# A change to a kernel

A Trainium2 kernel in raw Bass. Each change is traced through the code before it is run; then its result is given, and at the end why.

## The inputs

The reference program's inputs, by name, type and shape:

~~~text
L0_attn_x: float32 [8, 256, 128]
L0_attn_Wq: float32 [128, 1024]
L0_attn_Wk: float32 [128, 1024]
L0_attn_Wv: float32 [128, 256]
L0_attn_Wo: float32 [256, 128]
L0_attn_Wg: float32 [128, 8]
L0_attn_bg: float32 [8]
L0_attn_Wog: float32 [128, 256]
L0_ffn_weight: float32 [128, 128]
L0_ffn_bias: float32 [128]
L1_attn_q_w: float32 [128, 128]
L1_attn_q_b: float32 [128]
L1_attn_k_w: float32 [128, 128]
L1_attn_k_b: float32 [128]
L1_attn_v_w: float32 [128, 128]
L1_attn_v_b: float32 [128]
L1_attn_o_w: float32 [128, 128]
L1_attn_o_b: float32 [128]
L1_ffn_router_w: float32 [128, 16]
L1_ffn_wg_r: float32 [16, 128, 32]
L1_ffn_wu_r: float32 [16, 128, 32]
L1_ffn_wd_r: float32 [16, 32, 128]
L1_ffn_wg_s: float32 [2, 128, 64]
L1_ffn_wu_s: float32 [2, 128, 64]
L1_ffn_wd_s: float32 [2, 64, 128]
~~~

## The kernel

This version passes the check below. Parts that the changes do not touch are left out, as marked.

~~~python
from contextlib import ExitStack
import concourse.bass as bass
from concourse import mybir
ALU = mybir.AluOpType
ACT = mybir.ActivationFunctionType
AX = mybir.AxisListType
F32 = mybir.dt.float32
BF16 = mybir.dt.bfloat16
U32 = mybir.dt.uint32
RMAX = bass.bass_isa.ReduceOp.max
P = 128
B, S, D = 8, 256, 128
C = S // P
H, DV = 8, 32
# ... lines 15 to 17 left out
NH, HD = 16, 8
QG = 4
NE, ME = 16, 32
# ... lines 21 to 26 stand in the diff
    import numpy as np
    beta, thr = np.float32(0.95), np.float32(1.0)
    def spikes(cur):
# ... lines 30 to 46 left out
def wait_apart(eng, semaphore, value, met):
    value = value if isinstance(value, int) else eng.to_reg(value)
    eng.wait_ge(*met)
    eng.wait_ge(semaphore, value)
class Chain:
    def __init__(self, eng, sem, index, per):
        self.eng, self.sem, self.index, self.per, self.k = eng, sem, index, per, 0
    def link(self, ins):
        self.k += 1
        ins.then_inc(self.sem, 1)
    def meet(self):
        self.eng.wait_ge(self.sem, self.index * self.per + self.k)
    def __call__(self, ins, met=None):
        self.link(ins)
        value = self.index * self.per + self.k
        if met is None:
            self.eng.wait_ge(self.sem, value)
        else:
            wait_apart(self.eng, self.sem, value, met)
    def end(self):
        assert self.k == self.per, f"{self.k} links, {self.per} counted on"
def fused_layers(nc, a, out):
    x_dram = a["x"].rearrange("b (c p) d -> b p c d", p=P)
    out_dram = out.rearrange("b (c p) d -> b p c d", p=P)
    with ExitStack() as ctx:
        def sb(name, shape, dt=F32):
            return ctx.enter_context(nc.sbuf_tensor(name, shape, dt))
# ... lines 74 to 84 left out
        vb_r, ob_r = rows[:, H + D:H + 2 * D], rows[:, H + 2 * D:H + 3 * D]
        ident, later, upto = cst[:, 0:P], cst[:, P:2 * P], cst[:, 2 * P:3 * P]
        gmask = cst[:, 3 * P:3 * P + 4]
        rev = cst[:, 3 * P + 4:3 * P + 4 + NE]
        head_of = cst[:, 3 * P + 4 + NE:3 * P + 4 + NE + H]
        esel = cst[0:3 * NE, 3 * P + 4 + NE + H:]
        identb = sb("identb", [P, P], BF16)
# ... lines 92 to 94 left out
        wfT = sb("wfT", [P, D], BF16)
        half = sb("half", [P, 2])
        xa = sb("xa", [P, B * C, D])
# ... lines 98 to 100 left out
        lp = sb("lp", [P, B * C, P], BF16)
# ... lines 102 to 105 left out
        wq_t = sb("wq_t", [P, 2, D])
        q8 = sb("q8", [P, B * C, D], BF16)
        xs = sb("xs", [P, 2, C, D]); xT = sb("xT", [P, 2, S])
# ... lines 109 to 114 left out
        rs = sb("rs", [P, C, D]); bn = sb("bn", [P, C, 6]); mv = sb("mv", [P, C, 2]); rstd = sb("rstd", [P, 2, C])
        qy = sb("qy", [P, C, D]); q8T = sb("q8T", [P, S], BF16)
        fb = sb("fb", [P, C, D], BF16)
        x2T = sb("x2T", [P, S]); cur = sb("cur", [P, 3, S])
        n1 = sb("n1", [P, 3, S], BF16); n2 = sb("n2", [P, 3, S], BF16)
        qn = sb("qn", [P, 2, S], BF16); kn = sb("kn", [P, S], BF16); km = sb("km", [P, 2, QG, S], BF16)
        va = sb("va", [P, 2, C, NH, 32])
        ee = sb("ee", [P, 2, 4, C, S])
        tq = sb("tq", [P, QG, C * 4, 32]); rd = sb("rd", [P, QG, C * 4]); on = sb("on", [P, C * 4, QG, HD])
        aT = sb("aT", [P, S])
        arA = sb("arA", [P, C, D]); abn = sb("abn", [P, C, 6]); amv = sb("amv", [P, C, 2]); ars = sb("ars", [P, 2, C])
# ... lines 126 to 132 stand in the diff
        yo = sb("yo", [P, 2, C, D])
        bank = [ctx.enter_context(nc.psum_tensor(f"bank{i}", [P, 512], F32)) for i in range(8)]
        two = [bank[0], bank[2]]
        wqk_in = sem("wqk_in"); w_in = sem("w_in"); w2_in = sem("w2_in"); c_in = sem("c_in"); cst_in = sem("cst_in")
        x0_in = [sem("x0_in_first"), sem("x0_in_second")]; x0T_ps = sem("x0T_ps"); x0T_sb = sem("x0T_sb"); z_ps = sem("z_ps"); z_sb = sem("z_sb")
        am_ps = sem("am_ps"); am_sb = sem("am_sb"); gate = sem("gate"); la_sb = sem("la_sb"); setup = sem("setup")
        half_sb = sem("half_sb")
# ... lines 140 to 148 left out
        q8_sb = sem("q8_sb"); q8T_ps = sem("q8T_ps"); q8T_sb = sem("q8T_sb"); f_ps = sem("f_ps"); f_rd = sem("f_rd")
        x2_sb = sem("x2_sb"); x2T_ps = sem("x2T_ps"); x2T_sb = sem("x2T_sb"); qk_ps = sem("qk_ps"); qk_sb = sem("qk_sb")
        vv_ps = sem("vv_ps"); vv_sb = sem("vv_sb"); qk_n = sem("qk_n"); km_sb = sem("km_sb"); va_sb = sem("va_sb"); xo_sb = sem("xo_sb")
        sc_ps = sem("sc_ps"); e_sb = sem("e_sb"); pv_ps = sem("pv_ps"); tr_sb = sem("tr_sb"); aT_sb = sem("aT_sb")
        w_ps = sem("w_ps"); w_rd = sem("w_rd"); x3_sb = sem("x3_sb"); x3T_ps = sem("x3T_ps"); x3T_sb = sem("x3T_sb")
        lg_ps = sem("lg_ps"); lg_rd = sem("lg_rd"); lge = sem("lge"); cmb_sb = sem("cmb_sb"); cT_ps = sem("cT_ps")
        cT_sb = sem("cT_sb"); cB_ps = sem("cB_ps"); cB_sb = sem("cB_sb"); up_ps = sem("up_ps"); th_sb = sem("th_sb")
        hb_sb = sem("hb_sb"); hc_sb = sem("hc_sb"); dn_ps = sem("dn_ps"); dn_rd = sem("dn_rd"); yo_sb = sem("yo_sb")
        out_done = sem("out_done"); yo_free = sem("yo_free")
        amv_sb = sem("amv_sb"); ars_sb = sem("ars_sb"); cmv_sb = sem("cmv_sb"); crs_sb = sem("crs_sb")
        dmv_sb = sem("dmv_sb"); drs_sb = sem("drs_sb")
        k_q = sem("k_q"); k_a = sem("k_a"); k_lif = sem("k_lif"); k_n = sem("k_n"); k_c = sem("k_c")
        k_top = sem("k_top"); k_up = sem("k_up"); k_d = sem("k_d")
        c3_sb = sem("c3_sb"); k_c3 = sem("k_c3"); k_pa = sem("k_pa"); k_pc = sem("k_pc"); k_pd = sem("k_pd"); k_fin = sem("k_fin")
        def xg(k):
            return gT[:, 0].rearrange("p h t -> p (h t)")[:, k * B * C * D // 2:(k + 1) * B * C * D // 2].rearrange("p (n d) -> p n d", d=D)
# ... lines 165 to 171 left out
        def steps(eng, body):
# ... lines 173 to 176 left out
                body(m * 2, 0)
                body(m * 2 + 1, 1)
            for i in range(B - 2, B + 2):
                body(i, i % 2)
# ... lines 181 to 187 stand in the diff
            return True, True, True, True
        @block.sync
        def _(sp):
            sp.dma_start(cst[:], a["cst"]).then_inc(cst_in, 16)
            for k in range(2):
                sp.dma_start(xg(k), x_dram[k * B // 2:(k + 1) * B // 2].rearrange("b p c d -> p (b c) d")).then_inc(x0_in[k], 16)
                if k == 0:
                    sp.dma_start(wvg[:], a["wvg"]).then_inc(c_in, 16)
            sp.dma_start(rows[:], a["rows"]).then_inc(c_in, 16)
            for dst, name in ((wqkvo, "wqkvo"), (cols, "cols"), (wr, "wr"), (wup, "wup"), (wdn, "wdn")):
                sp.dma_start(dst[:], a[name]).then_inc(w2_in, 16)
            def load(b, par, p1, p2):
                if p2:
                    sp.wait_ge(r1_sb, b - 1)
                sp.dma_start(xs[:, par], x_dram[bass.ds(b, 1)].rearrange("a p c d -> p (a c) d")).then_inc(x_in[par], 16)
            batches(sp, load)
            def store(b, par, p1, p2):
                sp.wait_ge(yo_sb, b + 1)
                sp.dma_start(out_dram[bass.ds(b, 1)].rearrange("a p c d -> p (a c) d"), yo[:, par]).then_inc(out_done, 16)
# ... lines 207 to 211 left out
        def _(pe):
# ... lines 213 to 228 left out
            pe.wait_ge(c_in, 32)
# ... lines 230 to 360 left out
            def score(i, par, g):
                if g == 0:
                    pe.wait_ge(km_sb, i + 1)
                for half_ in range(2):
                    n = i * 8 + 2 * g + half_ - 1
                    if not (isinstance(n, int) and n < 1):
                        pe.wait_ge(e_sb, n)
                    score_half(i, par, g, half_)
            def values(i, par, g):
                if g == 0:
                    pe.wait_ge(va_sb, i + 1)
                pe.wait_ge(e_sb, i * 8 + 2 * g + 2)
                if g == 2:
                    pe.wait_ge(tr_sb, i * 2 + 1)
                if g == 0 and not (isinstance(i, int) and i < 1):
                    pe.wait_ge(tr_sb, i * 2)
                for c in range(C):
                    for q in range(4):
                        ins = nc.tensor.matmul(bank[4][32 * q:32 * q + 32, (g % 2) * S:(g % 2 + 1) * S],
                                               va[:, par, c, 4 * q + g, :], ee[:, g % 2, q, c, :],
                                               start=(c == 0), stop=(c == C - 1), skip_group_check=True)
                ins.then_inc(pv_ps, 1)
            def step(i, par):
                ahead, core, behind, experts = parts(i)
                aa, cc, mm = i + 1, i - 1, i - 2
                def up(k):
                    bk = up_bank(i, k)
                    for n in range(2):
                        ins = nc.tensor.matmul(bank[bk][:, n * S:(n + 1) * S], wup[:, k, n, :], x3T[:, par, :], start=True, stop=True)
                    ins.then_inc(up_ps, 1)
                def spread(k):
                    for n in range(2):
                        ins = nc.tensor.matmul(bank[6][:, n * S:(n + 1) * S], eselb[:, (2 * k + n) * P:(2 * k + n + 1) * P],
                                               cT[:], start=True, stop=True)
                    ins.then_inc(cB_ps, 1)
                if core:
# ... lines 397 to 404 stand in the diff
                    else:
                        pe.wait_ge(q8_sb, 3)
                        pe.wait_ge(vv_sb, aa)
                    if behind and not (isinstance(i, int) and i < 2):
                        pe.wait_ge(lg_rd, cc)
                    bt = bank[5][:, 0:P].bitcast(BF16)
                    for c in range(C):
# ... lines 412 to 439 stand in the diff
                        pe.wait_ge(f_rd, aa + 1)
                    else:
                        pe.wait_ge(vv_sb, B)
                        pe.wait_ge(lg_rd, cc)
                    for c in range(C):
                        ins = nc.tensor.matmul(bank[5][:, c * P:(c + 1) * P], aT[:, c * P:(c + 1) * P], wqkvo[:, 3, :],
# ... lines 446 to 456 stand in the diff
                        pe.wait_ge(w_rd, cc + 1)
                    for c in range(C):
                        ins = nc.tensor.transpose(bank[5][:, c * P:(c + 1) * P], arA[:, c, :], ident)
                    ins.then_inc(x2T_ps, 1)
                if core:
                    score(i, par, 2)
                if ahead:
                    pe.wait_ge(x2T_sb, aa + 1)
                    for n in range(2):
                        ins = nc.tensor.matmul(bank[5][:, n * S:(n + 1) * S], wqkvo[:, n, :], x2T[:], start=True, stop=True)
                    ins.then_inc(qk_ps, 1)
# ... lines 468 to 484 stand in the diff
                    if ahead:
                        pe.wait_ge(vv_sb, aa + 1)
                    for c in range(C):
                        ins = nc.tensor.transpose(bank[5][:, c * P:(c + 1) * P], crA[:, 1 - par, c, :], ident)
# ... lines 489 to 495 stand in the diff
                    for c in range(C):
                        ins = nc.tensor.matmul(bank[5][:, c * NE:(c + 1) * NE], x3T[:, 1 - par, c * P:(c + 1) * P], wr[:],
# ... lines 498 to 504 stand in the diff
                                pe.wait_ge(hc_sb, mm * (NBLK - 1) + k)
                            src = hc if k else hb
                            ins = nc.tensor.matmul(bank[6][:, c * P:(c + 1) * P], src[:, k, c * P:(c + 1) * P], wdn[:, k, :],
                                                   start=(k == 0), stop=(k == NBLK - 1))
# ... lines 509 to 511 left out
        def _(act):
# ... lines 513 to 533 left out
            nc.scalar.activation(lz[:, 2], lz[:, 1], ACT.Exp, scale=-1.0).then_inc(act_one, 1)
# ... lines 535 to 541 left out
            def attn(b, par, p1, p2):
# ... lines 543 to 570 left out
                nc.scalar.activation(el[:], bank[7][:, 0:256].rearrange("p (g t) -> p g t", g=G2), ACT.Exp).then_inc(we_sb, 1)
# ... lines 572 to 577 left out
            def exps(i, par, g):
                n = i * 4 + g - 1
                if not (isinstance(n, int) and n < 1):
                    act.wait_ge(pv_ps, n)
                for h_ in range(2):
                    act.wait_ge(sc_ps, i * 8 + 2 * g + h_ + 1)
                    for q in (2 * h_, 2 * h_ + 1):
                        ins = nc.scalar.activation(ee[:, g % 2, q], bank[q][:, :].rearrange("p (c t) -> p c t", c=C),
                                                   ACT.Exp, scale=1.0 / (STEPS * STEPS * float(HD) ** 0.5))
                    ins.then_inc(e_sb, 1)
            def step(i, par):
                ahead, core, behind, experts = parts(i)
                aa, cc, mm = i + 1, i - 1, i - 2
                def tanh(k, bk):
                    act.wait_ge(up_ps, mm * NBLK + k + 1)
                    if k >= 2:
                        act.wait_ge(hb_sb, mm * NBLK + k - 1)
                    nc.scalar.activation(th[:, k % 2], bank[bk][:, 0:S], ACT.Tanh, scale=0.5).then_inc(th_sb, 1)
                def spread(k):
                    act.wait_ge(cB_ps, mm * 2 + k + 1)
                    nc.scalar.activation(cB[:, 2 * k:2 * k + 2], bank[6][:, :].rearrange("p (n t) -> p n t", n=2),
                                         ACT.Copy).then_inc(cB_sb, 1)
                if core:
                    exps(i, par, 0)
                if experts:
                    tanh(0, up_bank(i, 0))
                if ahead:
                    act.wait_ge(q8T_ps, aa + 1)
                    if not (isinstance(i, int) and i < 0):
# ... lines 607 to 621 stand in the diff
                        act.wait_ge(vv_ps, aa)
                    nc.scalar.activation(x2T[:], bank[5][:, 0:S], ACT.Copy).then_inc(x2T_sb, 1)
                if core:
                    exps(i, par, 2)
                if ahead:
                    act.wait_ge(qk_ps, aa + 1)
                    if not (isinstance(i, int) and i < 0):
                        act.wait_ge(qk_n, aa)
                    for n in range(2):
# ... lines 631 to 636 stand in the diff
                    act.wait_ge(x3T_ps, cc + 1)
                    nc.scalar.activation(x3T[:, 1 - par], bank[5][:, 0:S], ACT.Copy).then_inc(x3T_sb, 1)
                if core:
                    exps(i, par, 3)
                if ahead:
                    act.wait_ge(qk_n, aa + 1)
                    if not (isinstance(aa, int) and aa < 2):
                        act.wait_ge(pv_ps, aa * 4 - 4)
                    for g in range(QG):
# ... lines 646 to 653 stand in the diff
            nc.gpsimd.memset(half[:], -0.5).then_inc(half_sb, 1)
            nc.gpsimd.memset(va[:], 0.0).then_inc(half_sb, 1)
            gp.wait_ge(half_sb, 2)
            nc.gpsimd.memset(va[:, :, :, :, HD:HD + 1], float(STEPS)).then_inc(half_sb, 1)
            gp.wait_ge(half_sb, 3)
            def take_xT(b, par, p1, p2):
                if p2:
                    wait_apart(gp, s_ps, b * 2 - 2, (half_sb, 3))
                nc.gpsimd.tensor_copy(xT[:, par, :], xTa[:, bass.ds(b, 1), :].rearrange("p a t -> p (a t)")).then_inc(xT_sb, 1)
            gp.wait_ge(x0T_sb, 1)
            take_xT(0, 0, False, False)
            gp.wait_ge(wmax, 1)
            nc.gpsimd.partition_all_reduce(sw[:, 1:2], sw[:, 0:1], P, RMAX).then_inc(wmax_all, 1)
            gp.wait_ge(la_sb, 1)
            def rsqrt(var, tmp, dst, chain, done):
                chain(nc.gpsimd.tensor_scalar(tmp, var, EPS, None, ALU.add))
                nc.gpsimd.tensor_tensor(dst, tmp, half[:, 0:C], ALU.pow).then_inc(done, 1)
            def norm1(b):
                wait_apart(gp, mv_sb, b + 1, (half_sb, 3))
                ch = Chain(gp, c_pow, b, 1)
                rsqrt(mv[:, :, 1], rstd[:, 0], rstd[:, 1], ch, rstd_sb)
                ch.end()
            def attn(b, par, p1, p2):
                if p1:
                    take_xT(b, par, p1, p2)
                    gp.wait_ge(we_ps, b)
                nc.gpsimd.tensor_copy(laB[:].rearrange("p (h v) -> p h v", h=H),
                                      la[:, bass.ds(b * 2 + 1, 1), :].rearrange("p a h -> p (a h)").unsqueeze(2)
                                      .to_broadcast([P, H, DV])).then_inc(laB_sb, 1)
                if p1:
                    norm1(b - 1)
                gp.wait_ge(we_sb, b + 1)
                gp.wait_ge(v_sb, b + 1)
                if p1:
                    gp.wait_ge(st_ps, b)
                nc.gpsimd.tensor_tensor(vw[:].rearrange("p (h v) -> p h v", h=H),
                                        vs[:, par, 0, :].rearrange("p (h v) -> p h v", h=H),
                                        wv[:].unsqueeze(2).to_broadcast([P, H, DV]), ALU.mult).then_inc(vw_sb, 1)
            batches(gp, attn)
            norm1(B - 1)
            gp.wait_ge(xmax, 1)
            nc.gpsimd.partition_all_reduce(sx[:, 1:2], sx[:, 0:1], P, RMAX).then_inc(xmax_all, 1)
            def step(i, par):
                ahead, core, behind, experts = parts(i)
                aa, cc, mm = i + 1, i - 1, i - 2
                def weigh(k):
# ... lines 700 to 728 stand in the diff
                    ch(nc.gpsimd.tensor_scalar(drs[:, 0], dmv[:, :, 1], EPS, None, ALU.add))
                    ch(nc.gpsimd.tensor_tensor(drs[:, 1], drs[:, 0], half[:, 0:C], ALU.pow), met=(half_sb, 3))
                    ch.end()
                    wait_apart(gp, yo_free, mm + 1, (half_sb, 3))
                    for c in range(C):
                        ins = nc.gpsimd.tensor_scalar(yo[:, par, c:c + 1, :], drA[:, c:c + 1, :], dmv[:, c, 0:1], drs[:, 1, c:c + 1],
                                                      ALU.subtract, ALU.mult)
                    ins.then_inc(yo_sb, 1)
            steps(gp, step)
        @block.vector
        def _(dve):
            V = nc.vector
            def quantize(ch, src, scale, y, m, dst):
                ch(V.tensor_scalar(y, src, scale, FP8_MAX, ALU.mult, ALU.min))
                ch(V.tensor_scalar(m.bitcast(U32), y.bitcast(U32), 0x7F800000, None, ALU.bitwise_and))
                ch(V.tensor_scalar(m, m, 2.0 ** -6, 1.5 * 2.0 ** 20, ALU.max, ALU.mult))
                ch(V.scalar_tensor_tensor(y, y, -FP8_MAX, m, ALU.max, ALU.add))
                return V.tensor_tensor(dst, y, m, ALU.subtract)
            def scale_of(ch, s):
                ch(V.tensor_scalar(s[:, 0:1], s[:, 1:2], 1e-12, None, ALU.max))
                ch(V.reciprocal(s[:, 1:2], s[:, 0:1]))
                ch(V.tensor_scalar(s[:, 2:3], s[:, 1:2], FP8_MAX, FP8_MAX, ALU.mult, ALU.min))
                ch(V.reciprocal(s[:, 3:4], s[:, 2:3]))
            one = Chain(dve, dve_one, 0, 100)
            dve.wait_ge(cst_in, 16)
            V.tensor_copy(eselb[:], esel)
            V.tensor_scalar(shut[:], later, -1e30, None, ALU.mult)
            V.tensor_copy(oneh[:], head_of.unsqueeze(2).to_broadcast([P, H, P]))
            V.tensor_copy(identb[:], ident).then_inc(setup, 1)
            one(V.memset(lp[:], 0.0))
            dve.wait_ge(c_in, 32)
            dve.wait_ge(z_ps, 1)
            V.tensor_tensor(lz[:, 0], bank[7][:, 0:B * C * H].rearrange("p (n h) -> p n h", h=H),
                            bg_r.unsqueeze(1).to_broadcast([P, B * C, H]), ALU.add).then_inc(z_sb, 1)
            dve.wait_ge(w_in, 16 * 3)
            one(V.tensor_scalar(wo[:], wo[:], 0.5, None, ALU.mult))
            V.tensor_reduce(sw[:, 0:1], ffw[:], AX.X, ALU.max, apply_absolute_value=True).then_inc(wmax, 1)
            dve.wait_ge(gate, 1)
            V.scalar_tensor_tensor(la[:], lz[:, 3], -1.0, lz[:, 1], ALU.mult, ALU.subtract).then_inc(la_sb, 1)
# ... lines 768 to 773 left out
            V.tensor_copy(lp[:, :, 2 * H:3 * H], cum[:, 1]).then_inc(lp_sb, 1)
# ... lines 775 to 777 left out
            V.tensor_scalar(lnT[:, B:2 * B, :], bt, -1.0, None, ALU.mult).then_inc(lpT2_sb, 1)
# ... lines 779 to 783 left out
            V.tensor_scalar(wdn[:, 0, :], wdn[:, 0, :], 0.5, None, ALU.mult).then_inc(wf_sb, 1)
            def stats(ch, r, bnb, mvb, mv_done):
                for c in range(C):
                    ins = V.bn_stats(bnb[:, c, :], r[:, c, :])
                ch(ins, met=(c_in, 32))
                for c in range(C):
                    ins = V.bn_aggr(mvb[:, c, :], bnb[:, c, :])
                ins.then_inc(mv_done, 1)
# ... lines 792 to 796 left out
            def gate_out(b):
# ... lines 798 to 806 left out
                V.scalar_tensor_tensor(oT[:, :, P:S], ogt[:, :, P:S], 1.0, t1[:], ALU.add, ALU.mult).then_inc(oT_sb, 1)
# ... lines 808 to 816 left out
            def normal(b, ch):
                ch(scaled(rs, mv, rstd, rstd_sb, b, lambda c: xa[:, bass.ds(b * 2 + c, 1), :]))
                ch.link(V.tensor_reduce(amax[:, bass.ds(b, 1)], xa[:, bass.ds(b * 2, 2), :], AX.XY, ALU.max,
                                        apply_absolute_value=True))
                ch.end()
            def attn(b, par, p1, p2):
# ... lines 823 to 825 left out
                for c in range(C):
                    dve.wait_ge(s_ps, b * 2 + c + 1)
                    dve.wait_ge(d_sb, b * 2 + c + 1)
                    for k in range(2):
                        ins = V.tensor_tensor(pp[:, c, 4 * k:4 * k + 4, :], bank[k][:, :].rearrange("p (h t) -> p h t", h=4),
                                              dd[:, c, 4 * k:4 * k + 4, :], ALU.mult)
# ... lines 832 to 838 left out
            V.tensor_reduce(sx[:, 0:1], amax[:, 0:B], AX.X, ALU.max).then_inc(xmax, 1)
            dve.wait_ge(xmax_all, 1)
            scale_of(one, sx)
            one(V.tensor_tensor(scl[:], sx[:, 3:4], sw[:, 3:4], ALU.mult))
            dve.wait_ge(half_sb, 3)
            thr = lif_thresholds()
            def quant(n, b0, b1):
                y, m = (gT[:, k].rearrange("p h t -> p (h t)")[:, 0:(b1 - b0) * S].rearrange("p (c d) -> p c d", d=D)
                        for k in range(2))
# ... lines 848 to 863 stand in the diff
                scaled(qy, amv, ars, ars_sb, aa, lambda c: arA[:, c:c + 1, :]).then_inc(x2_sb, 1)
                ch.end()
            def take_v(aa):
                dve.wait_ge(vv_ps, aa + 1)
                V.tensor_tensor(cur[:, 2, :].rearrange("p (c d) -> p c d", c=C),
                                bank[5][:, 0:S].rearrange("p (c d) -> p c d", c=C),
                                vb_r.unsqueeze(1).to_broadcast([P, C, D]), ALU.add).then_inc(vv_sb, 1)
            def over(n, lo, hi):
                to, before = (n1, n2) if n % 2 == 0 else (n2, n1)
                if n == 0:
                    return V.tensor_scalar(to[:, lo:hi], cur[:, lo:hi], thr[0], None, ALU.is_gt)
                return V.scalar_tensor_tensor(to[:, lo:hi], cur[:, lo:hi], thr[n], before[:, lo:hi], ALU.is_gt, ALU.add)
            def spikes_qk(aa, par):
                if not (isinstance(aa, int) and aa < 2):
                    dve.wait_ge(sc_ps, aa * 8 - 8)
                if not (isinstance(aa, int) and aa < 1):
                    dve.wait_ge(km_sb, aa)
                V.scalar_tensor_tensor(qn[:, par], cur[:, 0], thr[3], n1[:, 0], ALU.is_gt, ALU.add)
                V.scalar_tensor_tensor(kn[:], cur[:, 1], thr[3], n1[:, 1], ALU.is_gt, ALU.add).then_inc(qk_n, 1)
            def spikes_v(aa, par):
                if not (isinstance(aa, int) and aa < 2):
                    dve.wait_ge(pv_ps, aa * 4 - 4)
                V.scalar_tensor_tensor(va[:, par, :, :, 0:HD], cur[:, 2].rearrange("p (c h d) -> p c h d", c=C, h=NH), thr[3],
                                       n1[:, 2].rearrange("p (c h d) -> p c h d", c=C, h=NH), ALU.is_gt, ALU.add)\
                    .then_inc(va_sb, 1)
            def turn(i, pair):
                dve.wait_ge(pv_ps, i * 4 + 2 * pair + 2)
# ... lines 891 to 904 stand in the diff
                V.tensor_tensor(cr[:], bank[5][:, 0:S].rearrange("p (c d) -> p c d", c=C), xa[:, bass.ds(cc * 2, 2), :], ALU.add)\
                    .then_inc(w_rd, 1)
                dve.wait_ge(w_rd, cc + 1)
                ch = Chain(dve, k_c, cc, 1)
                stats(ch, cr, cbn, cmv, cmv_sb)
# ... lines 910 to 947 stand in the diff
                    .then_inc(k_d, 1)
# ... lines 949 to 984 stand in the diff
                    quant(2, 2, B)
                if core:
                    turn(i, 0)
                if ahead:
                    dve.wait_ge(qk_sb, aa + 1)
                    lif = Chain(dve, k_lif, aa, 6)
                    lif.link(over(0, 0, 2))
                if experts:
                    gated(mm, 3, up_bank(i, 3))
                if ahead:
                    if experts:
                        take_v(aa)
                    lif.meet()
                    lif.link(over(1, 0, 2))
                if experts:
                    hidden(mm, 3, up_bank(i, 3))
# ... lines 1001 to 1029 stand in the diff
def kernel(**inputs):
    import numpy as np
    import concourse.bacc as bacc
    from concourse.bass_utils import run_bass_kernel_spmd
    w = {k: np.asarray(v) for k, v in inputs.items()}
    heads = lambda m: m.reshape(D, H, P).transpose(2, 1, 0)
    wide = lambda m: m.transpose(1, 0, 2).reshape(D, -1)
    blocks = lambda m: m.reshape(-1, P, D).transpose(1, 0, 2)
    gates = np.concatenate([wide(w["L1_ffn_wg_s"]), wide(w["L1_ffn_wg_r"])], 1).reshape(D, NBLK, 1, P)
    ups = np.concatenate([wide(w["L1_ffn_wu_s"]), wide(w["L1_ffn_wu_r"])], 1).reshape(D, NBLK, 1, P)
    p = np.arange(P)
    esel = np.zeros((P, NBLK - 1, EPB, ME), np.float32)
    for row in range(3 * NE):
        e = row % NE
        esel[row, e // EPB, e % EPB, :] = 1.0
    cst = np.concatenate([
        np.eye(P), p[:, None] > p[None, :], p[:, None] <= p[None, :],
        (p[:, None] // HD) % QG == np.arange(QG)[None, :],
        np.broadcast_to(np.arange(NE, 0, -1)[None, :], (P, NE)),
        (p[:, None] % H == np.arange(H)[None, :]) & (p[:, None] < 3 * H),
        esel.reshape(P, -1)], 1).astype(np.float32)
    arrays = {
        "x": w["L0_attn_x"],
        "cst": cst,
        "rows": np.broadcast_to(np.concatenate([w["L0_attn_bg"], w["L0_ffn_bias"], w["L1_attn_v_b"], w["L1_attn_o_b"]])[None, :],
                                (P, H + 3 * D)),
        "cols": np.stack([w["L1_attn_q_b"], w["L1_attn_k_b"]], 1),
        "wqT": heads(w["L0_attn_Wq"]), "wkT": heads(w["L0_attn_Wk"]),
# ... lines 1058 to 1073 left out
~~~

## The check

Each version is built for the chip and then run in the instruction-level simulator with its race detector on. The run must end, and the outputs must be finite and agree with the reference within bounds. A version can fail by a data race, a semaphore race, a deadlock, NaN or inf, wrong values, a read of memory that it has not written, or a refusal by the build. The simulator fills memory that was never written with NaN and refuses most reads of bytes that still belong to an earlier tile.

## Change 1, to the kernel above

~~~diff
--- before.py
+++ after.py
@@ -21,6 +21,7 @@
 NBLK = 5
 EPB = P // ME
 EPS = 1e-5
+FLT_MAX = 3.4028234663852886e38
 FP8_MAX = 448.0
 STEPS = 4
 def lif_thresholds():
@@ -126,7 +127,8 @@
         crA = sb("crA", [P, 2, C, D]); cbn = sb("cbn", [P, C, 6]); cmv = sb("cmv", [P, C, 2]); crs = sb("crs", [P, 2, C])
         drA = sb("drA", [P, C, D]); dbn = sb("dbn", [P, C, 6]); dmv = sb("dmv", [P, C, 2]); drs = sb("drs", [P, 2, C])
         x3T = sb("x3T", [P, 2, S]); cr = sb("cr", [P, C, D])
-        lg = sb("lg", [P, 8, C, NE]); ls = sb("ls", [P, 8, C]); comb = sb("comb", [P, C, NE])
+        lg = sb("lg", [P, 5, C, NE]); ls = sb("ls", [P, 4, C]); m8 = sb("m8", [P, C, 8]); two8 = sb("two8", [P, C, 8])
+        comb = sb("comb", [P, C, NE])
         comb3 = sb("comb3", [P, C, 3, NE], BF16); crest = sb("crest", [P, C, NE])
         cT = sb("cT", [3 * NE, S], BF16); cB = sb("cB", [P, NBLK - 1, S])
         th = sb("th", [P, 2, S]); ha = sb("ha", [P, 2, S]); hb = sb("hb", [P, NBLK, S]); hc = sb("hc", [P, NBLK, S])
@@ -181,7 +183,7 @@
         def loads(b, par):
             return b * 8 - 8 * par + 16
         def up_bank(i, k):
-            return (7, 0, 1, 2, 3)[k] if isinstance(i, int) and i >= B else (7, 7, 7, 6, 7)[k]
+            return (7, 0, 1, 2, 3)[k] if isinstance(i, int) and i >= B else (7, 6, 7, 7, 6)[k]
         def parts(i):
             if isinstance(i, int):
                 return tuple(0 <= n < B for n in (i + 1, i, i - 1, i - 2))
@@ -397,8 +399,6 @@
                     score(i, par, 0)
                 if experts:
                     up(0)
-                if behind:
-                    values(cc, 1 - par, 3)
                 if ahead:
                     if isinstance(i, int) and i <= 0:
                         pe.wait_ge(q8_sb, i + 2)
@@ -412,28 +412,35 @@
                         ins = nc.tensor.transpose(bt[:, c * P:(c + 1) * P],
                                                   q8[:, bass.ds(aa * 2 + c, 1), :].rearrange("p a d -> p (a d)"), identb[:])
                     ins.then_inc(q8T_ps, 1)
+                if behind:
+                    values(cc, 1 - par, 3)
                 if experts:
                     wait_apart(pe, dn_rd, mm + 1, (c_in, 32))
-                    pe.wait_ge(c3_sb, mm + 1)
-                    ct = bank[6][:, 0:P].bitcast(BF16)
-                    for c in range(C):
-                        ins = nc.tensor.transpose(ct[0:3 * NE, c * P:(c + 1) * P], comb3[:, c].rearrange("p k e -> p (k e)"), identb[:])
-                    ins.then_inc(cT_ps, 1)
+                    up(1)
                 if ahead:
                     pe.wait_ge(q8T_sb, aa + 1)
                     for c in range(C):
                         ins = nc.tensor.matmul(bank[5][:, c * P:(c + 1) * P], q8T[:, c * P:(c + 1) * P], wfT[:],
                                                start=True, stop=True)
                     ins.then_inc(f_ps, 1)
-                if experts:
-                    pe.wait_ge(cT_sb, mm + 1)
-                    spread(0)
-                    if up_bank(i, 1) == 7:
-                        pe.wait_ge(hb_sb, mm * NBLK + 1)
-                    up(1)
                 if core:
                     score(i, par, 1)
                     values(i, par, 0)
+                if experts:
+                    if up_bank(i, 2) == up_bank(i, 0):
+                        pe.wait_ge(hb_sb, mm * NBLK + 1)
+                    up(2)
+                    if not ahead:
+                        up(3)
+                        up(4)
+                    block1 = mm * NBLK + 2 if isinstance(mm, int) else pe.to_reg(mm * NBLK + 2)
+                    wait_apart(pe, c3_sb, mm + 1, (c_in, 32))
+                    if up_bank(i, 1) == 6:
+                        pe.wait_ge(hb_sb, block1)
+                    ct = bank[6][:, 0:P].bitcast(BF16)
+                    for c in range(C):
+                        ins = nc.tensor.transpose(ct[0:3 * NE, c * P:(c + 1) * P], comb3[:, c].rearrange("p k e -> p (k e)"), identb[:])
+                    ins.then_inc(cT_ps, 1)
                 if behind:
                     pe.wait_ge(aT_sb, cc + 1)
                     if ahead:
@@ -446,11 +453,8 @@
                                                start=True, stop=True)
                     ins.then_inc(w_ps, 1)
                 if experts:
-                    pe.wait_ge(cB_sb, mm * 2 + 1)
-                    spread(1)
-                    if up_bank(i, 2) == 7:
-                        pe.wait_ge(hb_sb, mm * NBLK + 2)
-                    up(2)
+                    pe.wait_ge(cT_sb, mm + 1)
+                    spread(0)
                 if ahead:
                     pe.wait_ge(x2_sb, aa + 1)
                     if behind:
@@ -468,17 +472,19 @@
                 if core:
                     values(i, par, 1)
                 if experts:
-                    pe.wait_ge(cB_sb, mm * 2 + 2)
-                    up(3)
+                    pe.wait_ge(cB_sb, mm * 2 + 1)
+                    spread(1)
+                    if ahead:
+                        pe.wait_ge(hb_sb, mm * NBLK + 3)
+                        up(3)
                 if ahead:
                     pe.wait_ge(qk_sb, aa + 1)
                     for c in range(C):
                         ins = nc.tensor.matmul(bank[5][:, c * P:(c + 1) * P], x2T[:, c * P:(c + 1) * P], wqkvo[:, 2, :],
                                                start=True, stop=True)
                     ins.then_inc(vv_ps, 1)
-                if experts:
-                    if up_bank(i, 4) == 7:
-                        pe.wait_ge(hb_sb, mm * NBLK + 3)
+                if experts and ahead:
+                    pe.wait_ge(cB_sb, mm * 2 + 2)
                     up(4)
                 if behind:
                     pe.wait_ge(x3_sb, cc + 1)
@@ -489,7 +495,6 @@
                     ins.then_inc(x3T_ps, 1)
                 if core:
                     score(i, par, 3)
-                if core:
                     values(i, par, 2)
                 if behind:
                     pe.wait_ge(x3T_sb, cc + 1)
@@ -498,7 +503,8 @@
                                                start=True, stop=True)
                     ins.then_inc(lg_ps, 1)
                 if experts:
-                    pe.wait_ge(hb_sb, mm * NBLK + 4)
+                    pe.wait_ge(hb_sb, mm * NBLK + 5)
+                    pe.wait_ge(cB_sb, mm * 2 + 2)
                     for c in range(C):
                         for k in range(NBLK):
                             if c == 0 and k:
@@ -607,15 +613,17 @@
                         act.wait_ge(f_ps, aa)
                     nc.scalar.activation(q8T[:], bank[5][:, 0:P].bitcast(BF16), ACT.Copy).then_inc(q8T_sb, 1)
                 if experts:
+                    tanh(1, up_bank(i, 1))
+                if core:
+                    exps(i, par, 1)
+                if experts:
+                    tanh(2, up_bank(i, 2))
+                    if not ahead:
+                        tanh(3, up_bank(i, 3))
+                        tanh(4, up_bank(i, 4))
                     act.wait_ge(cT_ps, mm + 1)
                     nc.scalar.activation(cT[:], bank[6][0:3 * NE, 0:P].bitcast(BF16), ACT.Copy).then_inc(cT_sb, 1)
                     spread(0)
-                    tanh(1, up_bank(i, 1))
-                if core:
-                    exps(i, par, 1)
-                if experts:
-                    spread(1)
-                    tanh(2, up_bank(i, 2))
                 if ahead:
                     act.wait_ge(x2T_ps, aa + 1)
                     if not (isinstance(i, int) and i < 0):
@@ -631,6 +639,8 @@
                         ins = nc.scalar.activation(cur[:, n, :], bank[5][:, n * S:(n + 1) * S], ACT.Identity, bias=cols[:, n:n + 1])
                     ins.then_inc(qk_sb, 1)
                 if experts:
+                    spread(1)
+                if experts and ahead:
                     tanh(3, up_bank(i, 3))
                     tanh(4, up_bank(i, 4))
                 if behind:
@@ -646,8 +656,8 @@
                         ins = nc.scalar.activation(km[:, 1 - par, g], kn[:], ACT.Copy, scale=gmask[:, g:g + 1])
                     ins.then_inc(km_sb, 1)
                 if behind:
-                    act.wait_ge(lg_rd, cc + 1)
-                    nc.scalar.activation(lg[:, 1], lg[:, 0], ACT.Exp).then_inc(lge, 1)
+                    act.wait_ge(k_top, cc * 6 + 2)
+                    nc.scalar.activation(lg[:, 2], lg[:, 1], ACT.Exp).then_inc(lge, 1)
             steps(act, step)
         @block.gpsimd
         def _(gp):
@@ -700,29 +710,29 @@
                     gp.wait_ge(hb_sb, mm * NBLK + k + 1)
                     gp.wait_ge(cB_sb, mm * 2 + (k - 1) // 2 + 1)
                     nc.gpsimd.tensor_tensor(hc[:, k], hb[:, k], cB[:, k - 1], ALU.mult).then_inc(hc_sb, 1)
-                if ahead:
-                    wait_apart(gp, amv_sb, aa + 1, (half_sb, 3))
-                    rsqrt(amv[:, :, 1], ars[:, 0], ars[:, 1], Chain(gp, k_pa, aa, 1), ars_sb)
-                if experts:
-                    weigh(1)
-                if ahead:
-                    wait_apart(gp, x2_sb, aa + 1, (half_sb, 3))
-                    nc.gpsimd.tensor_tensor(xa[:, bass.ds(aa * 2, 2), :], arA[:], ob_r.unsqueeze(1).to_broadcast([P, C, D]),
-                                            ALU.add).then_inc(xo_sb, 1)
-                if behind:
-                    wait_apart(gp, cmv_sb, cc + 1, (half_sb, 3))
-                    rsqrt(cmv[:, :, 1], crs[:, 0], crs[:, 1], Chain(gp, k_pc, cc, 1), crs_sb)
-                if experts:
-                    for k in range(2, NBLK):
-                        weigh(k)
-                if behind:
-                    wait_apart(gp, cmb_sb, cc + 1, (half_sb, 3))
-                    ch = Chain(gp, k_c3, cc, 3)
+                if experts:
+                    wait_apart(gp, cmb_sb, mm + 1, (half_sb, 3))
+                    ch = Chain(gp, k_c3, mm, 3)
                     ch(nc.gpsimd.tensor_copy(comb3[:, :, 0], comb[:]))
                     ch(nc.gpsimd.tensor_tensor(crest[:], comb[:], comb3[:, :, 0], ALU.subtract), met=(half_sb, 3))
                     ch(nc.gpsimd.tensor_copy(comb3[:, :, 1], crest[:]))
                     nc.gpsimd.tensor_tensor(comb3[:, :, 2], crest[:], comb3[:, :, 1], ALU.subtract).then_inc(c3_sb, 1)
                     ch.end()
+                if ahead:
+                    wait_apart(gp, amv_sb, aa + 1, (half_sb, 3))
+                    rsqrt(amv[:, :, 1], ars[:, 0], ars[:, 1], Chain(gp, k_pa, aa, 1), ars_sb)
+                if experts:
+                    weigh(1)
+                if ahead:
+                    wait_apart(gp, x2_sb, aa + 1, (half_sb, 3))
+                    nc.gpsimd.tensor_tensor(xa[:, bass.ds(aa * 2, 2), :], arA[:], ob_r.unsqueeze(1).to_broadcast([P, C, D]),
+                                            ALU.add).then_inc(xo_sb, 1)
+                if behind:
+                    wait_apart(gp, cmv_sb, cc + 1, (half_sb, 3))
+                    rsqrt(cmv[:, :, 1], crs[:, 0], crs[:, 1], Chain(gp, k_pc, cc, 1), crs_sb)
+                if experts:
+                    for k in range(2, NBLK):
+                        weigh(k)
                 if experts:
                     wait_apart(gp, dmv_sb, mm + 1, (half_sb, 3))
                     ch = Chain(gp, k_pd, mm, 2)
@@ -848,16 +858,11 @@
                 ch = Chain(dve, k_q, n, 4)
                 quantize(ch, xa[:, b0 * C:b1 * C, :], sx[:, 2:3], y, m, q8[:, b0 * C:b1 * C, :]).then_inc(q8_sb, 1)
                 ch.end()
-            def ffn_a(aa):
+            def take_ffn(aa):
                 dve.wait_ge(f_ps, aa + 1)
                 V.scalar_tensor_tensor(fb[:], bank[5][:, 0:S].rearrange("p (c d) -> p c d", c=C), scl[:, 0:1],
                                        fb_r.unsqueeze(1).to_broadcast([P, C, D]), ALU.mult, ALU.add).then_inc(f_rd, 1)
-                dve.wait_ge(f_rd, aa + 1)
-                ch = Chain(dve, k_a, aa, 2)
-                ch(V.tensor_tensor(qy[:], fb[:], xa[:, bass.ds(aa * 2, 2), :], ALU.add))
-                stats(ch, qy, abn, amv, amv_sb)
-                return ch
-            def ffn_b(aa, ch):
+            def ffn_end(aa, ch):
                 if not (isinstance(aa, int) and aa < 1):
                     dve.wait_ge(x2T_ps, aa)
                     dve.wait_ge(xo_sb, aa)
@@ -891,14 +896,6 @@
                 if not (isinstance(i, int) and i < 1):
                     dve.wait_ge(aT_sb, i)
                 V.transpose(tq[:, 2 * pair:2 * pair + 2].rearrange("p g b r -> p (g b r)"), bank[4][:, :]).then_inc(tr_sb, 1)
-            def attend(cc):
-                dve.wait_ge(tr_sb, cc * 2 + 2)
-                ch = Chain(dve, k_n, cc, 2)
-                ch(V.reciprocal(rd[:], tq[:, :, :, HD]))
-                ch(V.tensor_tensor(on[:].rearrange("p b g d -> p g b d"), tq[:, :, :, 0:HD],
-                                   rd[:].unsqueeze(3).to_broadcast([P, QG, C * 4, HD]), ALU.mult))
-                V.transpose(aT[:], on[:].rearrange("p b g d -> p (b g d)")).then_inc(aT_sb, 1)
-                ch.end()
             def project_a(cc):
                 dve.wait_ge(w_ps, cc + 1)
                 dve.wait_ge(xo_sb, cc + 1)
@@ -910,38 +907,35 @@
                 ch.end()
             def project_b(cc, par):
                 scaled(cr, cmv, crs, crs_sb, cc, lambda c: crA[:, par, c:c + 1, :]).then_inc(x3_sb, 1)
-            def logits(cc):
+            def per_token(t):
+                return t.unsqueeze(2).to_broadcast([P, C, NE])
+            def route_begin(cc):
                 dve.wait_ge(lg_ps, cc + 1)
-                ch = Chain(dve, k_top, cc, 12)
-                lp = bank[5][:, 0:C * NE].rearrange("p (c e) -> p c e", c=C)
-                ch(V.tensor_reduce(ls[:, 0], lp, AX.X, ALU.max))
-                V.tensor_tensor(lg[:, 0], lp, ls[:, 0].unsqueeze(2).to_broadcast([P, C, NE]), ALU.subtract).then_inc(lg_rd, 1)
-                dve.wait_ge(lg_rd, cc + 1)
-                return ch
-            def top2(cc, ch):
-                bc = lambda t: t.unsqueeze(2).to_broadcast([P, C, NE])
-                rv = rev.unsqueeze(1).to_broadcast([P, C, NE])
-                d, e, k1, s1, d2, k2, s2, es = (lg[:, n] for n in range(8))
-                ch(V.scalar_tensor_tensor(k1, d, 0.0, rv, ALU.is_equal, ALU.mult))
-                ch(V.tensor_reduce(ls[:, 1], k1, AX.X, ALU.max))
-                ch(V.tensor_tensor(s1, k1, bc(ls[:, 1]), ALU.is_equal))
-                ch(V.scalar_tensor_tensor(d2, s1, -1e30, d, ALU.mult, ALU.add))
-                ch(V.tensor_reduce(ls[:, 2], d2, AX.X, ALU.max))
-                ch(V.tensor_tensor(s2, d2, bc(ls[:, 2]), ALU.is_equal))
-                ch(V.tensor_tensor(k2, s2, rv, ALU.mult))
-                ch(V.tensor_reduce(ls[:, 3], k2, AX.X, ALU.max))
-                ch(V.tensor_tensor(s2, k2, bc(ls[:, 3]), ALU.is_equal))
-                ch(V.tensor_tensor(k1, s1, s2, ALU.add))
+                V.tensor_copy(lg[:, 0], bank[5][:, 0:C * NE].rearrange("p (c e) -> p c e", c=C)).then_inc(lg_rd, 1)
+            def route_largest(cc):
+                wait_apart(dve, lg_rd, cc + 1, (c_in, 32))
+                for c in range(C):
+                    ins = V.max(m8[:, c, :], lg[:, 0, c, :])
+                return ins
+            def route_less():
+                V.tensor_copy(two8[:, :, 0:2], m8[:, :, 0:2])
+                return V.tensor_tensor(lg[:, 1], lg[:, 0], per_token(m8[:, :, 0]), ALU.subtract)
+            def route_mark():
+                for c in range(C):
+                    ins = V.match_replace(lg[:, 4, c, :], two8[:, c, :], lg[:, 0, c, :], FLT_MAX)
+                return ins
+            def route_pick(cc):
                 dve.wait_ge(lge, cc + 1)
-                V.tensor_reduce(ls[:, 4], e, AX.X, ALU.add)
-                ch(V.tensor_tensor(es, e, k1, ALU.mult))
-                ch.end()
-                ch = Chain(dve, k_up, cc, 3)
-                ch(V.tensor_reduce(ls[:, 5], es, AX.X, ALU.add))
-                ch(V.scalar_tensor_tensor(ls[:, 6], ls[:, 4], 1e-9, ls[:, 5], ALU.mult, ALU.add))
-                ch(V.reciprocal(ls[:, 7], ls[:, 6]))
-                V.scalar_tensor_tensor(comb[:], es, 0.5, bc(ls[:, 7]), ALU.mult, ALU.mult).then_inc(cmb_sb, 1)
-                ch.end()
+                V.tensor_reduce(ls[:, 0], lg[:, 2], AX.X, ALU.add)
+                return V.scalar_tensor_tensor(lg[:, 3], lg[:, 4], FLT_MAX, lg[:, 2], ALU.is_ge, ALU.mult)
+            def route_sum():
+                return V.tensor_reduce(ls[:, 1], lg[:, 3], AX.X, ALU.add)
+            def route_norm():
+                return V.scalar_tensor_tensor(ls[:, 2], ls[:, 0], 1e-9, ls[:, 1], ALU.mult, ALU.add)
+            def route_inverse():
+                return V.reciprocal(ls[:, 3], ls[:, 2])
+            def route_weights():
+                V.scalar_tensor_tensor(comb[:], lg[:, 3], 0.5, per_token(ls[:, 3]), ALU.mult, ALU.mult).then_inc(cmb_sb, 1)
             def gated(cc, k, bk):
                 dve.wait_ge(th_sb, cc * NBLK + k + 1)
                 V.scalar_tensor_tensor(ha[:, k % 2], th[:, k % 2], 1.0, bank[bk][:, 0:S], ALU.add, ALU.mult)\
@@ -949,36 +943,69 @@
             def hidden(cc, k, bk):
                 dve.wait_ge(k_d, cc * NBLK + k + 1)
                 V.tensor_tensor(hb[:, k], ha[:, k % 2], bank[bk][:, S:2 * S], ALU.mult).then_inc(hb_sb, 1)
-            def finish_a(mm, par):
+            def expert_sum(mm, par):
                 dve.wait_ge(dn_ps, mm + 1)
                 if not (isinstance(mm, int) and mm < 1):
                     dve.wait_ge(yo_sb, mm)
                 V.tensor_tensor(drA[:], bank[6][:, 0:S].rearrange("p (c d) -> p c d", c=C), crA[:, par], ALU.add).then_inc(dn_rd, 1)
-                dve.wait_ge(dn_rd, mm + 2)
-                ch = Chain(dve, k_fin, mm, 1)
-                stats(ch, drA, dbn, dmv, dmv_sb)
-                ch.end()
+            def means(r, bnb):
+                for c in range(C):
+                    ins = V.bn_stats(bnb[:, c, :], r[:, c, :])
+                return ins
+            def variances(mvb, bnb, mv_done):
+                for c in range(C):
+                    ins = V.bn_aggr(mvb[:, c, :], bnb[:, c, :])
+                ins.then_inc(mv_done, 1)
             def step(i, par):
                 ahead, core, behind, experts = parts(i)
                 aa, cc, mm = i + 1, i - 1, i - 2
                 if experts:
+                    route = Chain(dve, k_up, mm, 1)
                     gated(mm, 0, up_bank(i, 0))
+                    dve.wait_ge(k_top, mm * 6 + 6)
+                    route.link(route_inverse())
                     hidden(mm, 0, up_bank(i, 0))
+                    route.meet()
+                    route_weights()
+                    route.end()
                 if behind:
                     turn(cc, 1)
-                    attend(cc)
-                if ahead:
-                    links = ffn_a(aa)
                 if experts:
                     gated(mm, 1, up_bank(i, 1))
+                if behind:
+                    heads = Chain(dve, k_n, cc, 2)
+                    dve.wait_ge(tr_sb, cc * 2 + 2)
+                    heads.link(V.reciprocal(rd[:], tq[:, :, :, HD]))
+                if experts:
                     hidden(mm, 1, up_bank(i, 1))
-                if ahead:
-                    ffn_b(aa, links)
+                if behind:
+                    heads.meet()
+                    heads.link(V.tensor_tensor(on[:].rearrange("p b g d -> p g b d"), tq[:, :, :, 0:HD],
+                                               rd[:].unsqueeze(3).to_broadcast([P, QG, C * 4, HD]), ALU.mult))
+                if ahead:
+                    take_ffn(aa)
+                if behind:
+                    heads.meet()
+                    V.transpose(aT[:], on[:].rearrange("p b g d -> p (b g d)")).then_inc(aT_sb, 1)
+                    heads.end()
+                if ahead:
+                    links = Chain(dve, k_a, aa, 2)
+                    dve.wait_ge(f_rd, aa + 1)
+                    links.link(V.tensor_tensor(qy[:], fb[:], xa[:, bass.ds(aa * 2, 2), :], ALU.add))
+                if experts:
+                    gated(mm, 2, up_bank(i, 2))
+                if ahead:
+                    links.meet()
+                    links.link(means(qy, abn))
+                if experts:
+                    hidden(mm, 2, up_bank(i, 2))
+                if ahead:
+                    wait_apart(dve, k_a, aa * 2 + 2, (c_in, 32))
+                    variances(amv, abn, amv_sb)
                 if behind:
                     project_a(cc)
-                if experts:
-                    gated(mm, 2, up_bank(i, 2))
-                    hidden(mm, 2, up_bank(i, 2))
+                if ahead:
+                    ffn_end(aa, links)
                 if behind:
                     project_b(cc, 1 - par)
                 if isinstance(i, int) and i == 0:
@@ -1001,29 +1028,62 @@
                 if ahead:
                     lif.meet()
                     lif.link(over(2, 0, 2))
+                if experts:
+                    gated(mm, 4, up_bank(i, 4))
+                if ahead:
                     lif.meet()
                     spikes_qk(aa, 1 - par)
                     if not experts:
                         take_v(aa)
                 if experts:
-                    gated(mm, 4, up_bank(i, 4))
+                    hidden(mm, 4, up_bank(i, 4))
                 if ahead:
                     dve.wait_ge(vv_sb, aa + 1)
                     lif.link(over(0, 2, 3))
-                if experts:
-                    hidden(mm, 4, up_bank(i, 4))
+                if behind:
+                    route = Chain(dve, k_top, cc, 6)
+                    route_begin(cc)
                 if ahead:
                     lif.meet()
-                    lif(over(1, 2, 3))
-                    lif(over(2, 2, 3))
+                    lif.link(over(1, 2, 3))
+                if behind:
+                    route.link(route_largest(cc))
+                if ahead:
+                    lif.meet()
+                    lif.link(over(2, 2, 3))
+                if behind:
+                    route.meet()
+                    route.link(route_less())
+                if ahead:
+                    lif.meet()
                     spikes_v(aa, 1 - par)
                     lif.end()
                 if behind:
-                    top2(cc, logits(cc))
-                if experts:
-                    finish_a(mm, par)
+                    wait_apart(dve, k_top, cc * 6 + 2, (c_in, 32))
+                    route.link(route_mark())
+                if experts:
+                    expert_sum(mm, par)
+                    final = Chain(dve, k_fin, mm, 1)
+                if behind:
+                    route.meet()
+                    route.link(route_pick(cc))
+                if experts:
+                    dve.wait_ge(dn_rd, mm + 2)
+                    final.link(means(drA, dbn))
+                if behind:
+                    route.meet()
+                    route.link(route_sum())
+                if experts:
+                    wait_apart(dve, k_fin, mm + 1, (c_in, 32))
+                    variances(dmv, dbn, dmv_sb)
+                    final.end()
+                if behind:
+                    route.meet()
+                    route.link(route_norm())
+                    route.end()
                 if isinstance(i, int) and i < 0:
                     quant(1, 1, 2)
+            V.memset(two8[:], -FLT_MAX)
             dve.sem_inc(dn_rd, 1)
             quant(0, 0, 1)
             steps(dve, step)
~~~

### Trace

1. Hunks in order.
   - `FLT_MAX` is added.
   - `lg` has 5 slots and `ls` 4; `m8` and `two8` are new.
   - `up_bank` before the tail changes from (7,7,7,6,7) to (7,6,7,7,6). The tail stays (7,0,1,2,3) for `i >= B`.
   - PE: `values(cc,…,3)` moves after the q8T transposes, `up(1)` moves early, and `up(2)` follows `values(i,par,0)`. With `not ahead`, `up(3)` and `up(4)` follow at once. The cT transposes, `spread(0)` and `spread(1)` move later. The down product waits `hb_sb` +5 and `cB_sb` +2.
   - ACT: the tanh and spread order follows PE, and the Exp waits `k_top` and writes `lg[:,2]`.
   - GpSimd: the comb3 split moves to the step's head, indexed by `mm`.
   - DVE: `attend`, `ffn_a`, `top2` and `finish_a` are split into interleaved links. Routing uses `V.max` and `match_replace`, with chains `k_top` at 6 and `k_up` at 1.

2. Routing chain counts. The `k_top` links are largest 1, less 2, mark 3, pick 4, sum 5 and norm 6, which equals `per` = 6. ACT waits `cc * 6 + 2`, which is `route_less`, the writer of `lg[:, 1]`. One step later, `dve.wait_ge(k_top, mm * 6 + 6)` covers norm before `route_inverse` reads `ls[:,2]`. `k_up` has one link. For mm = 0 the values are 2, 6 and 1; for mm = 5 they are 32, 36 and 6. These agree.

3. Are the new tiles written before they are read? `V.memset(two8[:], -FLT_MAX)` fills columns 2 to 7, and `route_less` copies columns 0 to 1 from `m8`. `route_mark` waits for link 2. That increment sits on the tensor_tensor behind the copy in the strict FIFO that the PSUM page of the Trainium skill gives VectorE. `m8` is covered by `route.meet()` at link 1. `lg[:,4]` is written in full by mark, and pick meets link 3 before reading it. `lg[:,2]` is covered by `lge`. Nothing unwritten is read.

4. Is `comb` overwritten while GpSimd still splits the previous batch? `expert_sum(mm-1)` waited `dn_ps`. The down product behind it waited `hc_sb`, and GpSimd issues those `weigh` instructions after the split's links. The split's last reader of `crest` completed before `c3_sb`, which the cT transposes need, and cT leads to `cB_sb`, `weigh`, and then `dn_ps`. This order holds.

5. Middle trip, i = 4, mm = 2, ahead true. `up(0)` fills bank 7. `up(1)` fills bank 6 after `dn_rd` reaches 3, which is the startup increment plus two `expert_sum` calls. `up(2)` fills bank 7 after `hb_sb` reaches 11, which is `hidden(2,0)`. cT enters bank 6 after `hb_sb` reaches 12, which is `hidden(2,1)`. `spread(0)` follows `cT_sb`, and `spread(1)` waits `cB_sb` 5. `up(3)` in bank 7 waits `hb_sb` 13, and `up(4)` in bank 6 waits `cB_sb` 6. Each reuse has its reader's wait.

6. Could the middle trip deadlock? DVE's `gated 2` needs `tanh(2)`, which follows `exps(i,par,1)`. That needs `score(i,par,1)`, issued before `up(2)`. PE's cT wait needs `c3_sb`, which comes from `route_weights` at the head of the DVE step. `up(3)` needs `hidden 2`, which DVE issues before `turn(i, 0)`. `tanh(4)` needs `up(4)`, which needs ACT's `spread(1)`, issued earlier. `route_begin` needs `lg_ps`, and PE reaches it without needing any later DVE result. No cycle appears.

7. Static tail. `for i in range(B - 2, B + 2)` gives i = 6, 7, 8 and 9 with B = 8. From `0 <= n < B` over (i+1, i, i-1, i-2), i = 6 gives all true. i = 7 gives (8, 7, 6, 5), so ahead is false while core, behind and experts are true. i = 8 and i = 9 have core false.

8. Which banks do the unguarded `up(3)` and `up(4)` get at i = 7? `isinstance(i, int) and i >= B` is 7 >= 8, false, so `up_bank` is (7,6,7,7,6). The sequence with mm = 5 is:
   - `up(0)` to bank 7 and `up(1)` to bank 6;
   - `score(i, par, 1)` and `values(i, par, 0)`;
   - `pe.wait_ge(hb_sb, mm * NBLK + 1)`, value 26;
   - `up(2)` to bank 7;
   - `if not ahead:` `up(3)` to bank 7 and `up(4)` to bank 6, with no wait between.
   
   The wait that guards `up(3)` elsewhere, `pe.wait_ge(hb_sb, mm * NBLK + 3)`, stands under `if ahead:`.

9. Does anything else order block 2's readers before `up(3)`? Bank 7 after `up(2)` is read by ACT `tanh(2)`, which starts only after `up_ps` reaches 5·5+3 = 28. It is then read by DVE `gated` 2 and by `hidden` 2, which raises `hb_sb` to 28. PE's last relevant wait was `hb_sb` 26, and `up(3)` has only PE's own queue before it. Its two `start=True` matmuls overwrite columns 0:256 and 256:512, the halves that those readers take. So PE's write and the ACT and DVE reads of bank 7 are unordered. The PSUM page of the Trainium skill says that such access to one bank and quadrant by two engines must be guarded by a semaphore.

10. `up(4)` repeats this on bank 6. Block 1 is read by `tanh(1)`, `gated` 1 and `hidden` 1 (`hb_sb` 27), yet the wait for 27 (`block1`) comes after `up(4)`. The cT transposes then overwrite bank 6 without waiting for `hidden` 4 (30). At most, `score`'s `e_sb` waits imply ACT has reached parts of `exps`. That can cover `tanh(1)` only, never DVE's `hidden` 1.

11. i = 8 and 9: the banks are 7, 0, 1, 2 and 3, all distinct. `values(cc, 1 - par, 3)` at i = 8 waits `e_sb` 7·8+8 = 64, so all score reads are over before `up(1)` enters bank 0. At i = 9, the previous `hb_sb` +5 wait clears them. The shortcut is sound there and unsound only at i = 7.

12. Is i = 7 itself a hang? `tanh(3)` waits `hb_sb` 27 and `tanh(4)` waits 28. DVE raises both from counts PE has already supplied. The run proceeds into the conflict.

13. Weighing: the missing order at i = 7 is certain in the dependency graph. The wrong block data it would give is a consequence met later. The forecast is that the race detector reports PE's `up(3)` write to bank 7 against ACT's or DVE's reads of block 2, or the twin conflict on bank 6.

Verdict before the run: it fails with a data race (chance of passing: 3 in 100).

### Result

The version failed with a data race.

~~~text
PsumBankConflict: PSUM bank conflict (core 0): PE WRITE(bank6) and the earlier Activation READ(bank6) both use PSUM bank 6, partitions 0-31, and nothing orders them: the earlier instruction is Activation instruction #355 and engine PE is only synchronized with Activation instructions through #354.
Prior Instruction I-2425 : ACT Activation wait:S[up_ps]>=27 out=[dt.float32@th_set+256:[[512, 128], [1, 256]]] in=[dt.float32@bank6_set:[[512, 128], [1, 256]], 0, 0.5, 0] func=ActivationFunctionType.Tanh  update:S[th_sb]++1
Current Instruction I-1627 :  PE Matmult out=[dt.float32@bank6_set:[[512, 128], [1, 256]]] in=[dt.float32@x3T_set+256:[[512, 128], [1, 256]], dt.float32@wup_set+1024:[[1280, 128], [1, 128]]] start_tensor_calc=True stop_tensor_calc=True tile_size=(128, 128) tile_position=(0, 0) 
~~~

## Trying a fix

Step 10 found this: PE's bank 6 write at `wup_set+1024` is block 4, `up(4)` at i = 7, and the Activation read waiting `up_ps` 27 is `tanh(1)`. A repair must keep the guarded order wherever scores occupy banks 0 to 3, so `core` must choose, on PE and ACT.

~~~diff
--- before.py
+++ after.py
@@ -431,5 +431,5 @@
                         pe.wait_ge(hb_sb, mm * NBLK + 1)
                     up(2)
-                    if not ahead:
+                    if not core:
                         up(3)
                         up(4)
@@ -475,5 +475,5 @@
                     pe.wait_ge(cB_sb, mm * 2 + 1)
                     spread(1)
-                    if ahead:
+                    if core:
                         pe.wait_ge(hb_sb, mm * NBLK + 3)
                         up(3)
@@ -484,5 +484,5 @@
                                                start=True, stop=True)
                     ins.then_inc(vv_ps, 1)
-                if experts and ahead:
+                if experts and core:
                     pe.wait_ge(cB_sb, mm * 2 + 2)
                     up(4)
@@ -619,5 +619,5 @@
                 if experts:
                     tanh(2, up_bank(i, 2))
-                    if not ahead:
+                    if not core:
                         tanh(3, up_bank(i, 3))
                         tanh(4, up_bank(i, 4))
@@ -641,5 +641,5 @@
                 if experts:
                     spread(1)
-                if experts and ahead:
+                if experts and core:
                     tanh(3, up_bank(i, 3))
                     tanh(4, up_bank(i, 4))
~~~

At i = 7, `up(3)` now follows `hb_sb` 28 and `up(4)` follows `cB_sb` 12; cT follows `hb_sb` 27. ACT takes blocks 3 and 4 after `spread(1)`, matching PE, and DVE's order already fits, so no cycle appears. Every count stays the same. Trips 8 and 9 keep the early order in distinct banks. The remaining risk is a fault in those last trips that the first stop hid. Chance of passing: 88 in 100.

The patched version passed the check.

The pass confirms that the guarded order removes the reported conflict, in the simulator and not on a chip. The patch cures the fault and gives up only the early issue of blocks 3 and 4 at i = 7; the PE and ACT hunks were not run apart. "`core` must choose" is too strong: `i >= B`, which `up_bank` tests, would part the same trips. Waits before the early calls alone would not mend i = 7: the cT transposes would still overwrite block 4 in bank 6 without waiting for `hidden` 4. Making them wait for it would deadlock, because DVE reaches `hidden` 4 only after `turn(i, 0)`, which needs `values(i, par, 1)`, and PE issues that after the cT transposes.

## Why change 1 failed

The rule comes from the message and from the page named in step 9: two engines on one PSUM bank and quadrant need a semaphore between them. Before the change, `hb_sb` or `cB_sb` waits guarded the reuses by `up(3)` and `up(4)`. A chip is exposed too: colliding accesses raise an error, and blocks 1 and 2 can be overwritten before they are read (not run).

The trace in hindsight. The forecast was right. Step 8 decided it, with step 10 naming the reported bank.

Step 10 is false in "That can cover `tanh(1)` only". PE's `e_sb` waits before `up(4)` end at 58, raised by `exps(i, par, 0)`, and `tanh(1)` comes after that. `hb_sb` 26 reaches `tanh(0)` only. So `tanh(1)` is uncovered, as the message says.

Step 13 put the bank 7 pair first and bank 6 as its twin. The run reported bank 6, and the bank 7 race stands in the failing code but was not reported. The patched version has neither. Its pass also clears, for the simulator, the routing, `comb` and deadlock doubts of steps 2 to 6.

To carry over. When a change drops waits under one condition, check that on every trip where the condition holds the function choosing the buffers gives distinct ones, or that something else orders the reuse.
